# A change to a kernel

A Trainium2 kernel in raw Bass. Each change is traced through the code before it is run; then its result is given, and at the end why.

## The inputs

From the reference program:

~~~python
kernel_name = 'mk_flamingo_gated_d1_seqx_r4_bbd7c3'
~~~

The reference program's inputs, by name, type and shape:

~~~text
x: float32 [8, 256, 256]
ctx_1024: float32 [8, 120, 256]
g_xattn: float32 [1]
g_ffn: float32 [1]
L0_xattn_Wq: float32 [256, 256]
L0_xattn_bq: float32 [256]
L0_xattn_Wk: float32 [256, 256]
L0_xattn_bk: float32 [256]
L0_xattn_Wv: float32 [256, 256]
L0_xattn_bv: float32 [256]
L0_ffn_router_w: float32 [8, 256]
L0_ffn_gate_w: float32 [8, 704, 256]
L0_ffn_up_w: float32 [8, 704, 256]
L0_ffn_down_w: float32 [8, 256, 704]
~~~

## The kernel

This version passes the check below. Parts that the changes do not touch are left out, as marked.

~~~python
from contextlib import ExitStack
import concourse.bass as bass
from concourse import mybir
F32 = mybir.dt.float32
F32R = mybir.dt.float32r
BF16 = mybir.dt.bfloat16
I32 = mybir.dt.int32
U32 = mybir.dt.uint32
ALU = mybir.AluOpType
ACT = mybir.ActivationFunctionType
AX_X = mybir.AxisListType.X
P = 128
B, S, H = 8, 256, 256
K = 120
N = B * S
E, I = 8, 704
C = H // P
TB = S // P
# ... lines 19 to 25 stand in the diff
LAST = I - (CI - 1) * P
HALF = I // 2
GU = C * 2 * I
SIDE = I + LAST
ROW = SIDE + I
SPLIT = 3
THIRD = 4
RAW = 2
G = 336
BL = (G + P - 1) // P
BLOCK = tuple(min(P, G - P * k) for k in range(BL))
SIZES = (2 * P, 2 * P + 16, G)
FULL = BL - 1
MORE = (N - 1) // G
NP = E + MORE
NT = E * BL
NX = MORE * BL
# ... lines 43 to 49 left out
def flamingo_moe(nc, x, ctxT, g_x, g_f, WqT, WkT, Wv, bv, WrT, Wgu, Wd, WdL, out):
    with ExitStack() as stack:
        def sb(name, shape, dt=F32):
            return stack.enter_context(nc.sbuf_tensor(name, shape, dt))
        def sem(name):
            return stack.enter_context(nc.semaphore(name))
        rows = nc.dram_tensor("x1_rows", (N + 1, H), F32, kind="Internal").ap()
        raw_gu = sb("raw_gu", [P, RAW, GU])
        both = sb("both", [P, C * B * K + CI * H])
        ctx_sb = both[:, 0:C * B * K].rearrange("p (c n) -> p c n", c=C)
        raw_d = both[:, C * B * K - CI * H:].rearrange("p (r c n) -> p r c n", r=2, c=CI)
        wgu = sb("wgu", [P, SPLIT * 2 * C * ROW + LAST], F32R)
        wd = sb("wd", [P, SPLIT, CI, 2, H], F32R)
# ... lines 63 to 71 left out
        tri = sb("tri", [P, P], BF16)
        ones_b = sb("ones_b", [P, P], BF16)
        iota_p = sb("iota_p", [P, 1])
        iota_lo = sb("iota_lo", [P, P], BF16)
# ... lines 76 to 81 stand in the diff
        A = sb("A", [P, C, B, K + E])
        V_all = sb("V_all", [P, B * H])
        xin = sb("xin", [P, NTOK, H])
        mv1 = sb("mv1", [P, NTOK, 2])
        rs1 = sb("rs1", [P, NTOK])
        nm1 = sb("nm1", [P, NTOK])
        nwt = sb("nwt", [P, 3, NT])
# ... lines 89 to 93 left out
        cnt = sb("cnt", [P, 4, E])
        over = sb("over", [P, 1])
        slot = sb("slot", [P, NTOK])
        base = sb("base", [P, NTOK])
        slot_i = sb("slot_i", [P, 3, NTOK], I32)
        used = sb("used", [P, 1], I32)
        tokens = sb("tokens", [P, E], I32)
        r3 = sb("r3", [P, NTOK, 3, 2], BF16)
        picked = sb("picked", [P, 2, NT])
        stat = sb("stat", [P, 2, NT])
        table = sb("table", [P, NT], I32)
# ... lines 105 to 107 left out
        with ExitStack() as early:
# ... lines 109 to 116 left out
            x1 = sb_early("x1", [P, 2, TB, H])
# ... lines 118 to 122 left out
        def part(room, start, *dims):
            size = 1
            for d in dims:
                size *= d
            names = " ".join("abc"[:len(dims)])
            view = room[:, start:start + size]
            if len(dims) > 1:
                view = view.rearrange(f"p ({names}) -> p {names}", **dict(zip("abc", dims)))
            return view, start + size
        quiet = x1[:, 0, 0, :].bitcast(BF16)
        free_c = both[:, 0:C * B * K]
        def sorting(columns):
            ohhi, _ = part(free_c[:, 0:NTOK * columns // 2].bitcast(BF16), 0, NTOK, columns)
            at = NTOK * columns // 2
            ohlo, _ = part(free_c[:, at:at + NTOK * P // 2].bitcast(BF16), 0, NTOK, P)
            at += NTOK * P // 2
            uv, _ = part(free_c[:, at:at + NTOK * columns].bitcast(BF16), 0, NTOK, 2 * columns)
            return ohhi, ohlo, uv
        def raw_of(j, c):
            return raw_gu[:, j % RAW, 2 * I * c:2 * I * (c + 1)].rearrange("p (o s n) -> p s o n", o=2, s=2)
        def start_of(j, w_part, c):
            return ((j % SPLIT * 2 + w_part) * C + c) * ROW
        def halves(j, w_part, c):
            start = start_of(j, w_part, c)
            both_sides = wgu[:, start:start + 2 * SIDE].rearrange("p (s i) -> p s i", s=2)
            return both_sides[:, :, 0:I].rearrange("p s (o n) -> p s o n", o=2)
        def tails(j, w_part):
            start = start_of(j, w_part, 0)
            return wgu[:, start:start + C * ROW].rearrange("p (c n) -> p c n", c=C)[:, :, I:SIDE]
        def raw_tails(j):
            return raw_gu[:, j % RAW].rearrange("p (c n) -> p c n", c=C)[:, :, 2 * I - LAST:2 * I]
# ... lines 154 to 156 left out
        ohhi, ohlo, uv = sorting(NT)
        ohhi_x, ohlo_x, uv_x = sorting(NX)
        V, at = part(V_all, 0, SLOTS, W)
        prob, at = part(V_all, at, 2 * TB, KB)
        sr, at = part(V_all, at, NTOK, E)
        vr, at = part(V_all, at, NTOK, E)
        mean_w, at = part(V_all, at, P)
        rsel, _ = part(V_all[:, 0:NTOK * 3 * NT].bitcast(BF16), 0, NTOK, 6 * NT)
        sg, _ = part(V_all, NTOK * 3 * NT, 2, G)
        free_m = MT[:].rearrange("p c n -> p (c n)")
        lg, at = part(free_m, 0, NTOK, E)
        top, at = part(free_m, at, NTOK, E)
# ... lines 169 to 175 stand in the diff
        unread = xn[:, 0]
        sums = sum2[:, 0]
        off = sum2[:, 1]
        free_q = wqT[:].rearrange("p c n -> p (c n)")
        rk, at = part(free_q, 0, NTOK, E)
        rem, at = part(free_q, at, NTOK, 2, 2)
        beyond, at = part(free_q, at, E, MORE)
        xg, at = part(free_x, 0, SEATS * BL, H)
        xh, at = part(free_a, 0, BL, H)
        slot_f, at = part(free_a, at, NTOK)
        slot_h, _ = part(free_a[:, at:at + NTOK // 2].bitcast(BF16), 0, NTOK)
        at += NTOK // 2
        apart, at = part(free_a, at, THIRD, P)
        tabf, at = part(free_a, at, NT)
        tab2, at = part(free_a, at, NT)
        free_r = raw_gu[:, 0, :]
        iota_x, _ = part(free_r[:, 0:NX * NTOK // 2].bitcast(BF16), 0, NTOK, NX)
        at = NX * NTOK // 2
        past, at = part(free_r, at, NTOK, MORE)
        turns, at = part(free_r, at, NTOK)
        own, at = part(free_r, at, NTOK, E)
        place, at = part(free_r, at, NTOK)
        away, at = part(free_r, at, NTOK)
        far, at = part(free_r, at, NTOK)
        far_h, _ = part(free_r[:, at:at + NTOK // 2].bitcast(BF16), 0, NTOK)
        at += NTOK // 2
        rsel_x, _ = part(free_r[:, at:at + NTOK * 3 * NX].bitcast(BF16), 0, NTOK, 6 * NX)
        at += NTOK * 3 * NX
        tabx, at = part(free_r, at, 2, NX)
        iota_k, at = part(free_r, at, MORE, 1)
        done, at = part(free_r, at, MORE, E)
        ends, at = part(free_r, at, 3, E)
        ex_f, at = part(free_r, at, MORE)
        def seat(j, k):
            return xg[0:BLOCK[k], (j % SEATS) * BL + k, :]
        def index(j, k):
            if j < E:
                return table[0:BLOCK[k], BL * j + k:BL * j + k + 1]
            return table_x[0:BLOCK[k], BL * (j - E) + k:BL * (j - E) + k + 1]
        def moment(j, k, n):
            if j < E:
                return stat[0:BLOCK[k], n, BL * j + k:BL * j + k + 1]
            return stat_x[0:BLOCK[k], n, BL * (j - E) + k:BL * (j - E) + k + 1]
        ps = stack.enter_context(nc.psum_tensor("ps", [P, 8, 512], F32))
        d_x = [sem(f"d_x{i}") for i in range(B)]
        d_wv, d_bv, d_wr, d_g = sem("d_wv"), sem("d_bv"), sem("d_wr"), sem("d_g")
        d_ctx = [sem("d_ctx0"), sem("d_ctx1")]
# ... lines 223 to 229 stand in the diff
        t_v, v_v = sem("t_v"), sem("v_v")
        t_a, a_a = sem("t_a"), sem("a_a")
        v_wqx, t_wqbk = sem("v_wqx"), sem("t_wqbk")
        v_chain, v_quiet = sem("v_chain"), sem("v_quiet")
# ... lines 234 to 237 left out
        v_x1, v_aggr, a_sum, a_var = sem("v_x1"), sem("v_aggr"), sem("a_sum"), sem("a_var")
        d_row = [sem("d_row0"), sem("d_row1")]
        d_zrow = sem("d_zrow")
# ... lines 241 to 246 left out
        v_rsel, t_stat, v_stat = sem("v_rsel"), sem("t_stat"), sem("v_stat")
        v_sort = sem("v_sort")
        t_rk, v_lo, t_tab, v_tab = sem("t_rk"), sem("v_lo"), sem("t_tab"), sem("v_tab")
        d_gath = [[sem(f"d_gath{r}_{k}") for k in range(FULL)] for r in range(SEATS)]
# ... lines 251 to 255 left out
        t_gu, a_sg, v_h = sem("t_gu"), sem("a_sg"), sem("v_h")
        a_hT, v_hT = sem("a_hT"), sem("v_hT")
        t_y, v_out, t_y3, v_out3 = sem("t_y"), sem("v_out"), sem("t_y3"), sem("v_out3")
        v_used, v_over, p_more, v_more, t_more, v_where = sem("v_used"), sem("v_over"), sem("p_more"), sem("v_more"), sem("t_more"), sem("v_where")
# ... lines 260 to 270 stand in the diff
            else:
                eng.wait_ge(p_ld, j + 1 if j < SPLIT else j - (E - SPLIT) + 1)
        def load_of(j):
            return (j, 1) if j < E else (E + (j - E) % RAW, (j - E) // RAW + 1)
# ... lines 275 to 284 left out
        def count(eng, j):
            return eng.value_load(tokens[0:1, j:j + 1], min_val=0, max_val=N) if j < E else None
# ... lines 287 to 300 left out
        def third(eng, name, n_tokens, run, left_out=None):
# ... lines 302 to 324 left out
        def guess(eng, chain, var, t):
            ve, y = nwt[:, 0, t], nwt[:, 1, t]
            chain(eng.tensor_scalar(ve, var, EPS, None, ALU.add))
            return eng.tensor_scalar(y.bitcast(I32), ve.bitcast(I32), -0.5, float(MAGIC), ALU.mult, ALU.add)
# ... lines 329 to 337 left out
        def newton_fused(eng, chain, mean, rs, nm, t):
            ve, y, a = nwt[:, 0, t], nwt[:, 1, t], nwt[:, 2, t]
            for step in range(3):
                chain(eng.tensor_tensor(a, y, y, ALU.mult))
                chain(eng.scalar_tensor_tensor(out=a, in0=a, scalar=-0.5, in1=ve, op0=ALU.mult, op1=ALU.mult))
                chain(eng.scalar_tensor_tensor(out=rs if step == 2 else y, in0=a, scalar=1.5, in1=y, op0=ALU.add, op1=ALU.mult))
            return eng.scalar_tensor_tensor(out=nm, in0=mean, scalar=-1.0, in1=rs, op0=ALU.mult, op1=ALU.mult)
        ALL = slice(0, NTOK)
        OWN = 3
        FIRST, HERE = slice(0, 2 * TB), slice(2 * TB, TB * (OWN + 1))
        AWAY = slice(TB * (OWN + 1), NTOK)
# ... lines 349 to 353 left out
        def _(sp):
            def ap(t, c):
                return t.rearrange("(c p) n -> p c n", c=c)
            for c in range(C):
                sp.dma_start(wkT[:, c, :], WkT[P * c:P * c + P, :]).then_inc(d_wq[c], 16)
            xv = x.rearrange("b (t p) h -> b p t h", p=P)
            sp.dma_start(xin[:, 0:TB, :], xv[0]).then_inc(d_x[0], 16)
            sp.dma_start(wv[:, :, 0:H], ap(Wv, C)).then_inc(d_wv, 16)
            for b in range(2, B):
                sp.dma_start(xin[:, TB * b:TB * b + TB, :], xv[b]).then_inc(d_x[b], 16)
                if b == 2:
                    sp.dma_start(wrT[:], ap(WrT, C)).then_inc(d_wr, 16)
                    sp.dma_start(wrl[:], WrT[H - 1:H, :].to_broadcast([P, E])).then_inc(d_wr, 16)
            def load_gu(j, of):
# ... lines 368 to 374 stand in the diff
            def load_d(j, of, tail):
                if j == SPLIT:
                    sp.wait_ge(a_xhT, 1)
                elif j:
                    before = j if j < SPLIT else j - 1
                    if before > HAND_D:
                        sp.wait_ge(a_hd, before - HAND_D)
                    low_d_done(sp, before - 1)
                place = raw_d[:, room_d(j)]
                sp.dma_start(place[:, 0:CI - 1].rearrange("p c n -> p (c n)"), of).then_inc(d_d[load_of(j)[0]], 16)
                for start in (0, LAST):
                    sp.dma_start(place[start:start + LAST, CI - 1, :], tail).then_inc(d_d[load_of(j)[0]], 16)
            load_d(0, Wd[0], WdL[0])
            load_gu(0, Wgu[0])
# ... lines 389 to 394 stand in the diff
                load_gu(e, Wgu[e])
                load_d(e, Wd[e], WdL[e])
            sp.wait_ge(v_used, 1)
            sizes = [count(sp, j) for j in range(E)]
            def run(j):
                if j == E:
                    sp.wait_ge(v_where, 2)
                sp.wait_ge(a_hg, j - RAW + 1 - HAND_GU)
                e = sp.value_load(expert_x[0:1, j - E:j - E + 1], min_val=0, max_val=E - 1)
# ... lines 404 to 406 left out
            surplus(sp, "sp", run)
            def sent(r):
                def both_of(first):
                    third(sp, "sp", sizes[r + SEATS], lambda: sp.wait_ge(d_scat[r], 16 * (first + BL)),
                          lambda: sp.wait_ge(d_scat[r], 16 * (first + FULL)))
                if r + SEATS < E:
                    third(sp, "sp", sizes[r], lambda: both_of(BL), lambda: both_of(FULL))
                else:
                    third(sp, "sp", sizes[r], lambda: sp.wait_ge(d_scat[r], 16 * BL),
                          lambda: sp.wait_ge(d_scat[r], 16 * FULL))
# ... lines 417 to 419 left out
        def _(pool):
# ... lines 421 to 427 left out
            for make in kinds:
                make().then_inc(k_pool, 1)
            fl = dict(allow_small_or_imprecise_dtypes=True)
            pool.wait_ge(k_pool, 5)
            pool.affine_select(out=ident[:], in_=ident[:], compare_op=ALU.not_equal, fill=1.0, base=0,
                               pattern=[[-1, P]], channel_multiplier=1).then_inc(k_pool, 1)
            pool.affine_select(out=tri[:], in_=tri[:], compare_op=ALU.is_gt, fill=0.0, base=0,
                               pattern=[[1, P]], channel_multiplier=-1).then_inc(k_pool, 1)
            pool.iota(iota_p[:], pattern=[[0, 1]], base=0, channel_multiplier=1, **fl).then_inc(k_pool, 1)
# ... lines 437 to 442 stand in the diff
                    pool.wait_ge(a_hg, j + 1 - HAND_GU)
                raw, hi, lo = raw_of(j, c), halves(j, 0, c), halves(j, 1, c)
                for n in range(pieces):
                    where = (slice(None), n // 2, n % 2) if pieces > 1 else slice(None)
                    pool.tensor_tensor(lo[where], raw[where], hi[where].bitcast(F32), ALU.subtract)
                if c == C - 1:
                    pool.tensor_tensor(tails(j, 1), raw_tails(j), tails(j, 0).bitcast(F32), ALU.subtract).then_inc(p_lg, 1)
            def low_gu(j, pieces):
                for c in range(C):
                    low_gu_chunk(j, c, pieces)
            def low_d(j, pieces):
                if j >= HAND_D:
                    pool.wait_ge(a_hd, j + 1 - HAND_D)
                raw = raw_d[:, room_d(j)]
                for c in range(0, CI, CI // pieces):
                    some = slice(c, c + CI // pieces)
                    ins = pool.tensor_tensor(wd[:, j % SPLIT, some, 1, :], raw[:, some, :],
                                             wd[:, j % SPLIT, some, 0, :].bitcast(F32), ALU.subtract)
                ins.then_inc(p_ld, 1)
            linked = [0]
            def link(ins):
                linked[0] += 1
                ins.then_inc(p_chain, 1)
                pool.wait_ge(p_chain, linked[0])
# ... lines 467 to 469 left out
            pool.tensor_scalar(V[96:P], bvb[96:P].unsqueeze(1).to_broadcast([P - 96, SLOTS, W]), tgn[96:P, 0:1], None,
                               ALU.mult).then_inc(p_vb, 1)
# ... lines 472 to 474 left out
            def own_d(e):
                pool.wait_ge(d_d[e], 48)
                link(pool.tensor_copy(wd[:, e % SPLIT, :, 0, :], raw_d[:, room_d(e)]))
                low_d(e, 3)
            def own_gu(e):
                pool.wait_ge(d_gu[e], 16)
                for c in range(C):
                    pool.tensor_copy(halves(e, 0, c), raw_of(e, c))
                link(pool.tensor_copy(tails(e, 0), raw_tails(e)))
                low_gu(e, 4)
# ... lines 485 to 492 stand in the diff
            link(pool.tensor_tensor(rem[:, :, 0], mv2[:], r3[:, :, 0], ALU.subtract))
            link(pool.tensor_copy(r3[:, :, 1], rem[:, :, 0]))
            link(pool.tensor_tensor(rem[:, :, 1], rem[:, :, 0], r3[:, :, 1], ALU.subtract))
            pool.tensor_copy(r3[:, :, 2], rem[:, :, 1]).then_inc(p_r3, 1)
            for par in range(2):
                pool.wait_ge(d_row[par], 16 * (B // 2))
            pool.wait_ge(d_zrow, 16)
            pool.wait_ge(v_tab, 1)
            def fetch(j, k, signal):
                pool.indirect_dma_start(
                    out=seat(j, k), out_offset=None, in_=rows,
                    in_offset=bass.IndirectOffsetOnAxis(ap=index(j, k), axis=0)).then_inc(signal, 16)
            def send(j, k, signal):
# ... lines 506 to 509 left out
                pool.indirect_dma_start(
                    out=out, out_offset=bass.IndirectOffsetOnAxis(ap=index(j, k), axis=0),
                    in_=seat(j, k), in_offset=None, bounds_check=N - 1,
                    oob_is_err=False).then_inc(signal, 16)
            def sent(r):
                def both_of(first):
                    third(pool, "pool", sizes[r + SEATS], lambda: pool.wait_ge(d_scat[r], 16 * (first + BL)),
                          lambda: pool.wait_ge(d_scat[r], 16 * (first + FULL)))
                if r + SEATS < E:
                    third(pool, "pool", sizes[r], lambda: both_of(BL), lambda: both_of(FULL))
                else:
                    third(pool, "pool", sizes[r], lambda: pool.wait_ge(d_scat[r], 16 * BL),
                          lambda: pool.wait_ge(d_scat[r], 16 * FULL))
            def gather_full(j):
                r = j % SEATS
                if j >= SEATS:
                    third(pool, "pool", sizes[j - SEATS], lambda: pool.wait_ge(d_scat[r], 16 * BL),
# ... lines 527 to 529 left out
            def gather_rest(j):
                if j == 0:
                    pool.wait_ge(v_used, 1)
                sizes.append(count(pool, j))
                third(pool, "pool", sizes[j], lambda: fetch(j, FULL, d_rest[j % SEATS]))
            def scatter_full(j):
                for k in range(FULL):
                    send(j, k, d_scat[j % SEATS])
            def scatter_rest(j):
                third(pool, "pool", sizes[j], lambda: send(j, FULL, d_scat[j % SEATS]))
            sizes = []
# ... lines 541 to 546 stand in the diff
            low_d(SPLIT - 1, 1)
            gather_rest(AHEAD)
            for j in range(1, E - AHEAD):
                gather_full(j + AHEAD)
# ... lines 551 to 553 left out
                gather_rest(j + AHEAD)
                scatter_rest(j - 1)
            for j in range(E - AHEAD - 1, E):
                scatter_full(j)
# ... lines 558 to 564 stand in the diff
                    for r in range(SEATS):
                        sent(r)
                if j >= E + SEATS:
                    pool.wait_ge(d_more_out, 16 * BL * (j - SEATS - E + 1))
                for k in range(BL):
                    fetch(j, k, d_more_in)
                low_gu(j, 1)
                low_d(j, 1)
                for k in range(BL):
# ... lines 574 to 576 left out
        def _(act):
            rv = rows[0:N].rearrange("(b t p) h -> b p t h", p=P, t=TB)
# ... lines 579 to 586 left out
            act.dma_start(bvb[:, 0:H], bv.to_broadcast([P, H])).then_inc(d_bv, 16)
# ... lines 588 to 594 left out
            def norm1(i):
# ... lines 596 to 601 left out
                for k in range(TB):
                    t = TB * i + k
                    ins = act.activation(xn[:, i % 2, k, 0:H - 1], xin[:, t, 0:H - 1], ACT.Identity,
                                         scale=rs1[:, t:t + 1], bias=nm1[:, t:t + 1])
                ins.then_inc(a_xn, 1)
            def scored(q):
                n, m = q // 2, q % 2
                act.wait_ge(t_a, q + 1)
# ... lines 610 to 616 left out
            def exps(i):
                act.wait_ge(v_max, i + 1)
                if i >= 2:
                    act.wait_ge(t_t2, i - 1)
                    act.wait_ge(v_x1, i - 1)
                for k in range(TB):
                    t, at = TB * i + k, TB * (i % 2) + k
                    ins = act.activation(prob[:, at, 0:K], scores_of(i)[:, k, 0:K], ACT.Exp, scale=-1.0,
                                         bias=negmax[:, t:t + 1], accum_out=prob[:, at, K:KB])
                ins.then_inc(a_exp, 1)
            def turned2(i):
# ... lines 628 to 630 left out
                act.activation(pT[:], ps[0:KB, 3, 0:S], ACT.Copy).then_inc(a_pT, 1)
# ... lines 632 to 639 left out
            def high_gu(j, part, parts):
                c = part * C // parts
                some = slice(None) if parts == C else slice(part % 2, part % 2 + 1)
                high(raw_of(j, c)[:, some], halves(j, 0, c)[:, some])
                if part == parts - 1:
                    high(raw_tails(j), tails(j, 0)).then_inc(a_hg, 1)
            def high_d(j, part, parts):
                size = CI // parts
                some = slice(size * part, size * (part + 1))
# ... lines 649 to 651 left out
            def statistics(i):
                n, t = 3 * (i - B + 2), slice(TB * i, TB * i + TB)
                act.wait_ge(v_x1, i + 1)
                if n:
                    act.wait_ge(a_var, 1)
                for k in range(TB):
                    ins = act.activation(unread[:, k, :], x1[:, i % 2, k, :], ACT.Identity, accum_out=sums[:, k:k + 1])
                ins.then_inc(a_sum, 1)
# ... lines 660 to 663 left out
                for k in range(TB):
                    ins = act.activation(unread[:, k, :], x1[:, i % 2, k, :], ACT.Square, bias=off[:, k:k + 1], accum_out=sums[:, k:k + 1])
                ins.then_inc(a_sum, 1)
# ... lines 667 to 683 left out
            act.activation(tg[:], ps[:, 7, 0:2], ACT.Tanh, scale=float(H)).then_inc(a_tg, 1)
# ... lines 685 to 696 left out
            for i in range(B):
                turned2(i)
                if i:
                    act.wait_ge(v_x1, i)
                    act.dma_start(rv[i - 1], x1[:, (i - 1) % 2]).then_inc(d_row[(i - 1) % 2], 16)
                if i + 3 < B:
                    norm1(i + 3)
                if i + 1 < B:
                    exps(i + 1)
# ... lines 706 to 714 stand in the diff
                act.activation(apart[:, t, :], iota_lo[:], ACT.Abs, scale=-1.0, bias=slot_f[:, t:t + 1]).then_inc(a_off, 1)
            for t in range(THIRD):
                act.wait_ge(a_off, t + 1)
                ins = act.activation(ohlo[:, t, :], apart[:, t, :], ACT.Relu, scale=-1.0, bias=1.0)
            ins.then_inc(a_lo, 1)
            split_first_gu(1)
            act.wait_ge(d_d[SPLIT - 1], 48)
            high_d(SPLIT - 1, 0, 1)
            split_first_gu(SPLIT - 1)
            def gathered(j, k):
# ... lines 725 to 728 left out
                if j >= E:
                    act.wait_ge(d_more_in, 16 * BL * (j - E + 1))
# ... lines 731 to 734 left out
                else:
                    third(act, "act", sizes[j - SEATS], lambda: act.wait_ge(d_rest[j % SEATS], 32),
# ... lines 737 to 768 left out
            def split_gu(j):
                act.wait_ge(d_gu[load_of(j)[0]], 16 * load_of(j)[1])
                act.wait_ge(t_gu, 2 * CI * (j - SPLIT + 1))
                for n in range(4):
                    high_gu(j, n, 4)
            def split_d(j, n):
                if n == 0:
                    act.wait_ge(d_d[load_of(j)[0]], 48 * load_of(j)[1])
                    act.wait_ge(t_y, FULL * (j - SPLIT + 1))
                    act.wait_ge(t_y3, j - SPLIT + 1)
# ... lines 779 to 785 left out
            act.wait_ge(v_used, 1)
            sizes = [count(act, 0)]
            act.wait_ge(v_stat, 1)
# ... lines 789 to 818 left out
            def run(j):
# ... lines 820 to 831 left out
                act.wait_ge(d_more_out, 16 * BL * (j - E + 1))
            surplus(act, "act", run)
        @block.tensor
        def _(pe):
# ... lines 836 to 845 left out
            def score_weights(q):
# ... lines 847 to 853 left out
                last.then_inc(t_a, 1)
            def router_mean():
                pe.wait_ge(d_wr, 32)
                pe.wait_ge(k_pool, 5)
# ... lines 858 to 861 left out
            def turn_wv():
                pe.wait_ge(d_wv, 16)
                pe.wait_ge(k_pool, 6)
# ... lines 865 to 947 left out
            def spread_gates():
                pe.wait_ge(d_g, 32)
                pe.wait_ge(k_pool, 5)
                pe.matmul(ps[:, 7, 0:2], mean_w[0:1, :], gates[0:1, :], start=True, stop=True).then_inc(t_tg, 1)
            query_bias()
            for _ in range(5):
                pe.matmul(ps[:, 7, 0:2 * H], quiet[:, 0:P], quiet[:], start=True, stop=True)
            turn_wv()
# ... lines 956 to 962 stand in the diff
            pe.wait_ge(a_a, 2)
            scores(0)
            turn_bv()
# ... lines 966 to 972 left out
            for i in range(B):
                turn2(i)
                if i + 1 < B:
                    scores(i + 1)
                if i + 2 < B:
                    turn1(i + 2)
                values(i)
                if i + 1 < B:
                    context(i + 1)
# ... lines 982 to 988 stand in the diff
            for t in range(NTOK):
                last = pe.matmul(ps[:, 0, E * (t + 1):E * (NTOK + 1)].rearrange("p (t e) -> p t e", e=E), ones_b[:],
# ... lines 991 to 1013 stand in the diff
                for k in range(FULL):
                    pe.wait_ge(a_xh, FULL * j + k + 1)
                    for c in range(C):
# ... lines 1017 to 1053 left out
            def down(j, n_tokens):
# ... lines 1055 to 1058 left out
                def add(k, s):
                    i = ORDER[s]
                    some = slice(P * k, P * k + BLOCK[k])
                    pairs = [(2 * i, 0), (2 * i, 1), (2 * i + 1, 0)] if i < CI - 1 else [(2 * i, 0), (2 * i, 1)]
                    for n, (h_part, w_part) in enumerate(pairs):
                        last = pe.matmul(y_of(j, k), hT[:, h_part, some], wd[:, j % SPLIT, i, w_part, :],
# ... lines 1065 to 1067 left out
                for k in range(FULL):
                    for s in range(CI - 1):
                        if k == 0:
                            pe.wait_ge(v_hT, CI * j + s + 1)
                        add(k, s)
                    if j == E - 1:
                        pe.wait_ge(v_hT, CI * j + CI)
                        add(k, CI - 1).then_inc(t_y, 1)
                if j != E - 1:
                    pe.wait_ge(v_hT, CI * j + CI)
                    for k in range(FULL):
                        add(k, CI - 1).then_inc(t_y, 1)
                def last_block():
                    if j + 1 < E:
                        pe.wait_ge(v_xhT3, j + 2)
                    for s in range(CI):
                        last = add(FULL, s)
# ... lines 1085 to 1092 stand in the diff
                sizes.append(count(pe, j + 2))
                if j + 1 < E:
                    turn_x(j + 1, sizes[j + 1])
                down(j, sizes[j])
            def run(j):
                if j == E:
# ... lines 1099 to 1101 left out
                                         start=(t == 0), stop=(t == NTOK - 1))
                    for t in range(NTOK):
                        last = pe.matmul(ps[:, 3, 0:6 * NX], ohlo_x[:, t, :], rsel_x[:, t, :],
                                         start=(t == 0), stop=(t == NTOK - 1))
# ... lines 1106 to 1112 stand in the diff
                down(j, None)
            surplus(pe, "pe", run)
        @block.vector
        def _(dve):
            chained = [0]
            def link(ins):
                chained[0] += 1
                ins.then_inc(v_chain, 1)
                dve.wait_ge(v_chain, chained[0])
            def measured(lo, hi):
                for b in range(lo, hi):
                    dve.wait_ge(d_x[b], 16)
                    for k in range(TB):
                        ins = dve.bn_stats(st1[:, TB * b + k, :], xin[:, TB * b + k, :])
                return ins
            def moments(t):
                for n in range(t.start, t.stop):
                    ins = dve.bn_aggr(mv1[:, n, :], st1[:, n, :])
                return ins
            def scales(t, chain):
                link(guess(dve, link, mv1[:, t, 1], t))
                newton_fused(dve, chain, mv1[:, t, 0], rs1[:, t], nm1[:, t], t).then_inc(v_st1, 1)
# ... lines 1135 to 1137 left out
            dve.tensor_tensor(wqx[:, :, 0:H - 1], wqT[:, :, 0:H - 1], wqT[:, :, H - 1:H].to_broadcast([P, C, H - 1]),
                              ALU.subtract).then_inc(v_wqx, 1)
# ... lines 1140 to 1143 left out
            def context(i):
                dve.wait_ge(t_v, i + 1)
                dve.tensor_scalar(V[0:K, i % SLOTS, :], ps[0:K, 6, 0:W], tgn[0:K, 0:1], None, ALU.mult).then_inc(v_v, 1)
            def minima(i):
                dve.wait_ge(t_s, i + 1)
                dve.tensor_copy(sr[:, TB * i:TB * i + TB, :], scores_of(i)[:, :, K:K + E])
                dve.tensor_reduce(negmax[:, TB * i:TB * i + TB], scores_of(i)[:, :, 0:K], AX_X, ALU.min).then_inc(v_max, 1)
# ... lines 1151 to 1154 left out
            def residual(i):
                dve.wait_ge(t_pv, i + 1)
                if i >= 2:
                    dve.wait_ge(d_row[i % 2], 16 * (i // 2))
                for k in range(TB):
                    t = TB * i + k
                    ins = dve.scalar_tensor_tensor(out=x1[:, i % 2, k, :], in0=ps[:, 4 + k, 0:H],
                                                   scalar=rsum[:, t:t + 1], in1=xin[:, t, :],
                                                   op0=ALU.mult, op1=ALU.add)
                ins.then_inc(v_x1, 1)
            def statistics(i, k):
                dve.bn_stats(st2[:, TB * i + k, :], x1[:, i % 2, k, :]).then_inc(v_chain, 1)
                chained[0] += 1
            def moments2(i):
                dve.wait_ge(v_chain, chained[0])
                for k in range(TB):
                    ins = dve.bn_aggr(mv2[:, TB * i + k, :], st2[:, TB * i + k, :])
                ins.then_inc(v_aggr, 1)
            def router_part(i):
                dve.tensor_copy(vr[:, TB * i:TB * i + TB, :], ps[:, 4:4 + TB, H:W]).then_inc(v_vr, 1)
            def logits(t, values):
                dims = [P, t.stop - t.start, E]
# ... lines 1177 to 1179 left out
            def link_across(ins):
                chained[0] += 1
                ins.then_inc(v_chain, 1)
# ... lines 1183 to 1190 left out
                dve.wait_ge(v_chain, chained[0])
# ... lines 1192 to 1194 left out
            dims = [P, C, B, E]
            dve.tensor_tensor(A[:, :, :, K:K + E], wrT[:].unsqueeze(2).to_broadcast(dims),
                              wrl[:].unsqueeze(1).unsqueeze(1).to_broadcast(dims), ALU.subtract).then_inc(v_ax, 1)
# ... lines 1198 to 1200 left out
            for c in range(C):
                ins = dve.tensor_tensor(wrc[:, c, :], wrT[:, c, :], ps[:, 6, 8:8 + E], ALU.subtract)
            ins.then_inc(v_wrc, 1)
            scales(HERE, link_across)
            dve.wait_ge(v_st1, 2)
            link(moments(AWAY))
            guess(dve, link, mv1[:, AWAY, 1], AWAY).then_inc(v_guess1, 1)
# ... lines 1208 to 1214 stand in the diff
                residual(i)
                router_part(i)
                context(i + 1)
                if i < B - 2:
                    dve.wait_ge(v_x1, i + 1)
# ... lines 1220 to 1223 left out
            sums(B - 1)
            link(dve.tensor_tensor(scale[:], rsum[:], rs1[:], ALU.mult))
            dve.wait_ge(v_max, B)
            dve.wait_ge(v_vr, B - 1)
            EARLY, LATE = slice(0, NTOK - TB), slice(NTOK - TB, NTOK)
            logits(EARLY, vr[:, EARLY])
            dve.wait_ge(t_pv, B)
            logits(LATE, ps[:, 4:4 + TB, H:W])
            dims = [P, NTOK, E]
            link(dve.tensor_reduce(best[:], lg[:], AX_X, ALU.max))
            link(dve.tensor_tensor(top[:], lg[:], best[:].unsqueeze(2).to_broadcast(dims), ALU.is_equal))
            link(dve.tensor_tensor(top[:], top[:], iota_w[:].to_broadcast(dims), ALU.mult))
            link(dve.tensor_reduce(first[:], top[:], AX_X, ALU.max))
            dve.tensor_tensor(oh[:, 0:NTOK, :], iota_w[:].to_broadcast(dims), first[:].unsqueeze(2).to_broadcast(dims),
                              ALU.is_equal).then_inc(v_sort, 1)
            dve.tensor_scalar(base[:], first[:], -float(N), float(E * N), ALU.mult, ALU.add)
            residual(B - 1)
            dve.wait_ge(v_sort, 1)
            dve.wait_ge(t_rk, 1)
            link(dve.tensor_tensor(rk[:], ps[:, 0, 0:NTOK * E].rearrange("p (t e) -> p t e", e=E), oh[:, 0:NTOK, :], ALU.mult))
            link(dve.tensor_reduce(slot[:], rk[:], AX_X, ALU.add))
            link(dve.tensor_tensor(slot_i[:, 0, :], slot[:], base[:], ALU.add))
            dve.tensor_scalar(slot_i[:, 1, :], slot_i[:, 0, :], P - 1, None, ALU.bitwise_and)
            link(dve.tensor_scalar(slot_i[:, 2, :], slot_i[:, 0, :], 7, None, ALU.logical_shift_right))
            dve.tensor_copy(slot_f[:], slot_i[:, 1, :]).then_inc(v_slot, 1)
            dve.tensor_copy(slot_h[:], slot_i[:, 2, :]).then_inc(v_slot, 1)
            dve.wait_ge(v_slot, 1)
# ... lines 1251 to 1274 stand in the diff
            dve.tensor_copy(used[:], over[:]).then_inc(v_over, 1)
            dve.wait_ge(t_stat, 1)
# ... lines 1277 to 1285 stand in the diff
            roots(stat, NT).then_inc(v_stat, 1)
            def turned_x(j):
                dve.wait_ge(a_xhT, j + 1)
                dve.tensor_tensor(xhT[:, j % 2, 1, :, 0:FULL * P], TURNED, xhT[:, j % 2, 0, :, 0:FULL * P].bitcast(F32),
                                  ALU.subtract).then_inc(v_xhT, 1)
            def turned_x3(j, n_tokens):
                def low():
                    dve.wait_ge(a_xhT3, j + 1)
                    dve.tensor_tensor(xhT[:, j % 2, 1, :, REST], TURNED3, xhT[:, j % 2, 0, :, REST].bitcast(F32),
                                      ALU.subtract).then_inc(v_xhT3, 1)
                third(dve, "dve", n_tokens, low, lambda: dve.sem_inc(v_xhT3, 1))
            def gated(q):
# ... lines 1298 to 1300 left out
                if chunk(q) < CI - 1:
                    dve.tensor_tensor(up, sg[:, q % 2, :], up, ALU.mult).then_inc(v_h, 1)
                else:
                    dve.tensor_tensor(up[0:LAST], sg[LAST:P, q % 2, :], up[LAST:P], ALU.mult).then_inc(v_h, 1)
            def low_h(q):
# ... lines 1306 to 1308 left out
                if i < CI - 1:
                    dve.tensor_tensor(hT[:, 2 * i + 1, :], h, hT[:, 2 * i, :].bitcast(F32), ALU.subtract).then_inc(v_hT, 1)
                else:
                    dve.tensor_tensor(hT[LAST:P, PARTS - 1, :], h[0:LAST], hT[0:LAST, PARTS - 1, :].bitcast(F32),
                                      ALU.subtract).then_inc(v_hT, 1)
            def finish(j, n_tokens):
                def add(k):
# ... lines 1316 to 1320 left out
                    return dve.scalar_tensor_tensor(out=seat(j, k), in0=y_of(j, k), scalar=tg[0:size, 1:2], in1=seat(j, k),
                                                    op0=ALU.mult, op1=ALU.add)
                for k in range(FULL):
                    add(k).then_inc(v_out, 1)
                third(dve, "dve", n_tokens, lambda: add(FULL).then_inc(v_out3, 1), lambda: dve.sem_inc(v_out3, 1))
            def low_d(j):
                dve.wait_ge(a_hd, j + 1 - HAND_D)
                raw = raw_d[:, room_d(j)]
                for c in range(0, CI, CI // 2):
                    some = slice(c, c + CI // 2)
                    ins = dve.tensor_tensor(wd[:, j % SPLIT, some, 1, :], raw[:, some, :],
                                            wd[:, j % SPLIT, some, 0, :].bitcast(F32), ALU.subtract)
                ins.then_inc(v_ld, 1)
            def experts(j, n_tokens, n_next):
# ... lines 1335 to 1343 left out
                if j and SPLIT <= j + AHEAD < E:
                    low_d(j + AHEAD)
                finish(j, n_tokens)
# ... lines 1347 to 1364 stand in the diff
            def where():
                dve.wait_ge(p_more, 1)
                dve.wait_ge(p_ld, SPLIT)
                dve.wait_ge(v_ld, E - SPLIT)
                dve.wait_ge(a_hd, E - HAND_D)
                link(dve.tensor_tensor(past[:], slot[:].unsqueeze(2).to_broadcast([P, NTOK, MORE]), bounds[:].to_broadcast([P, NTOK, MORE]), ALU.is_ge))
                link(dve.tensor_reduce(turns[:], past[:], AX_X, ALU.add))
                link(dve.memset(ends[:, 1, :], 0.0))
                link(dve.tensor_tensor_scan(ends[:, 0, :], cnt[:, 1, :], ends[:, 1, :], 0.0, ALU.add, ALU.add))
                link(dve.tensor_tensor(ends[:, 2, :], ends[:, 0, :], cnt[:, 1, :], ALU.subtract))
                link(dve.tensor_tensor(own[:], oh[:, 0:NTOK, :], ends[:, 2:3, :].to_broadcast([P, NTOK, E]), ALU.mult))
                link(dve.tensor_reduce(place[:], own[:], AX_X, ALU.add))
                link(dve.tensor_tensor(place[:], place[:], turns[:], ALU.add))
                link(dve.tensor_scalar(place[:], place[:], -1.0, float(N), ALU.add, ALU.mult))
                link(dve.tensor_scalar(away[:], turns[:], -float(G), None, ALU.mult))
                link(dve.tensor_tensor(place[:], place[:], away[:], ALU.add))
                link(dve.tensor_tensor(place[:], place[:], slot[:], ALU.add))
                link(dve.tensor_scalar(away[:], turns[:], 0.5, float(1 << 20), ALU.is_lt, ALU.mult))
                link(dve.tensor_tensor(slot_i[:, 0, :], place[:], away[:], ALU.add))
# ... lines 1384 to 1389 left out
                dims = [P, NTOK, NX]
# ... lines 1391 to 1393 left out
                spread_rows(ohhi_x, rsel_x, 0, NTOK, NX).then_inc(v_more, 1)
# ... lines 1395 to 1402 left out
                roots(stat_x, NX).then_inc(v_where, 1)
# ... lines 1404 to 1439 left out
~~~

## The check

Each version is built for the chip and then run in the instruction-level simulator with its race detector on. The run must end, and the outputs must be finite and agree with the reference within bounds. A version can fail by a data race, a semaphore race, a deadlock, NaN or inf, wrong values, a read of memory that it has not written, or a refusal by the build. The simulator fills memory that was never written with NaN and refuses most reads of bytes that still belong to an earlier tile.

## Change 1, to the kernel above

~~~diff
--- before.py
+++ after.py
@@ -19,7 +19,7 @@
 KB = K + 1
 W = H + E
 SLOTS = 4
-FIRST_ROWS = 12
+ROWS = (6, 12)
 HAND_GU, HAND_D = 1, 2
 NTOK = N // P
 CI = (I + P - 1) // P
@@ -76,6 +76,7 @@
         iota_t = sb("iota_t", [P, NTOK, 1], BF16)
         iota_w = sb("iota_w", [P, 1, E])
         bounds = sb("bounds", [P, 1, MORE])
+        iota_hi = sb("iota_hi", [P, 1, NT], BF16)
         MT = sb("MT", [P, C, H])
         negc = sb("negc", [P, C])
         wqbk = sb("wqbk", [P, C])
@@ -169,7 +170,6 @@
         scale, at = part(free_m, at, NTOK)
         best, at = part(free_m, at, NTOK)
         first, at = part(free_m, at, NTOK)
-        iota_hi, _ = part(free_m[:, at:at + NT * NTOK // 2].bitcast(BF16), 0, NTOK, NT)
         early_w = raw_gu[:, 1, :]
         wkT, at = part(early_w, 0, C, H + 1)
         wvT, at = part(early_w, at, C, H + P)
@@ -223,7 +223,7 @@
         d_wq = [sem(f"d_wq{c}") for c in range(C)]
         d_gu, d_d = [sem(f"d_gu{j}") for j in range(E + RAW)], [sem(f"d_d{j}") for j in range(E + RAW)]
         a_hg, a_hd = sem("a_hg"), sem("a_hd")
-        p_lg, v_lg, p_ld, v_ld = sem("p_lg"), sem("v_lg"), sem("p_ld"), sem("v_ld")
+        p_lg, p_ld, v_ld = sem("p_lg"), sem("p_ld"), sem("v_ld")
         k_pool = sem("k_pool")
         a_tg, t_tg = sem("a_tg"), sem("t_tg")
         t_mt, a_neg, a_mt, a_wqbk = sem("t_mt"), sem("a_neg"), sem("a_mt"), sem("a_wqbk")
@@ -260,11 +260,6 @@
         idle = sem("idle")
         def room_d(j):
             return 1 if j < SPLIT else (j + 1) % 2
-        def low_gu_done(eng, j):
-            if j == 1:
-                eng.wait_ge(v_lg, 1)
-            else:
-                eng.wait_ge(p_lg, j if j else 1)
         def low_d_done(eng, j):
             if SPLIT <= j < E:
                 eng.wait_ge(v_ld, j - SPLIT + 1)
@@ -368,7 +363,7 @@
                 if j >= RAW:
                     if j - RAW >= HAND_GU:
                         sp.wait_ge(a_hg, j - RAW + 1 - HAND_GU)
-                    low_gu_done(sp, j - RAW)
+                    sp.wait_ge(p_lg, j - RAW + 1)
                 elif j == 1:
                     sp.wait_ge(t_u, 2)
                 sp.dma_start(raw_gu[:, j % RAW], of).then_inc(d_gu[load_of(j)[0]], 16)
@@ -389,6 +384,10 @@
             load_gu(1, Wgu[1])
             for e in range(1, SPLIT):
                 load_d(e, Wd[e], WdL[e])
+                if e == SPLIT - 1:
+                    sp.wait_ge(v_x1, B)
+                    sp.dma_start(rows[N - S:N].rearrange("(t p) h -> p t h", p=P), x1[:, (B - 1) % 2]).then_inc(d_row[(B - 1) % 2], 16)
+                    sp.dma_start(rows[N:N + 1, :], x1[0:1, (B - 1) % 2, 0, :]).then_inc(d_zrow, 16)
                 load_gu(e + 1, Wgu[e + 1])
             load_d(SPLIT, Wd[SPLIT], WdL[SPLIT])
             for e in range(SPLIT + 1, E):
@@ -437,6 +436,7 @@
             pool.iota(iota_lo[:], pattern=[[1, P]], base=0, channel_multiplier=0, **fl).then_inc(k_pool, 1)
             pool.iota(iota_w[:].rearrange("p a b -> p (a b)"), pattern=[[-1, E]], base=E, channel_multiplier=0, **fl).then_inc(k_pool, 1)
             pool.iota(iota_t[:].rearrange("p a b -> p (a b)"), pattern=[[1, NTOK]], base=-NTOK, channel_multiplier=0, **fl).then_inc(k_pool, 1)
+            pool.iota(iota_hi[:].rearrange("p a (e k) -> p (a e) k", e=E), pattern=[[NTOK, E], [1, BL]], base=0, channel_multiplier=0, **fl).then_inc(k_pool, 1)
             pool.iota(bounds[:].rearrange("p a b -> p (a b)"), pattern=[[G, MORE]], base=G, channel_multiplier=0, **fl).then_inc(k_pool, 1)
             def low_gu_chunk(j, c, pieces):
                 if j >= HAND_GU:
@@ -485,8 +485,6 @@
             own_d(0)
             own_gu(0)
             own_d(1)
-            pool.wait_ge(t_a, 4)
-            pool.iota(iota_hi.rearrange("p t (e k) -> p t e k", e=E), pattern=[[0, NTOK], [NTOK, E], [1, BL]], base=0, channel_multiplier=0, **fl).then_inc(k_pool, 1)
             pool.wait_ge(v_aggr, B - 2)
             pool.wait_ge(a_var, 2)
             link(pool.tensor_copy(r3[:, :, 0], mv2[:]))
@@ -541,6 +539,7 @@
             for j in range(AHEAD):
                 gather_full(j)
                 gather_rest(j)
+            low_gu(1, 1)
             low_gu_chunk(SPLIT - 1, 0, 1)
             low_gu_chunk(SPLIT - 1, 1, 1)
             gather_full(AHEAD)
@@ -558,7 +557,7 @@
                 scatter_rest(j)
             def run(j):
                 if j == E:
-                    pool.wait_ge(p_lg, E - 1)
+                    pool.wait_ge(p_lg, E)
                     pool.iota(iota_x[:].rearrange("p t (e k) -> p t e k", e=MORE), pattern=[[0, NTOK], [NTOK, MORE], [1, BL]], base=0, channel_multiplier=0, **fl)
                     pool.iota(iota_k[:].rearrange("p a b -> p (a b)"), pattern=[[1, MORE]], base=0, channel_multiplier=0, **fl).then_inc(p_more, 1)
                     pool.wait_ge(v_where, 1)
@@ -706,9 +705,6 @@
                 if i + 2 < B:
                     turned1(i + 2)
             statistics(B - 2)
-            act.wait_ge(v_x1, B)
-            act.dma_start(rv[B - 1], x1[:, (B - 1) % 2]).then_inc(d_row[(B - 1) % 2], 16)
-            act.dma_start(rows[N:N + 1, :], x1[0:1, (B - 1) % 2, 0, :]).then_inc(d_zrow, 16)
             statistics(B - 1)
             act.wait_ge(v_slot, 1)
             for t in range(THIRD):
@@ -956,7 +952,7 @@
             score_weights(0)
             score_weights(1)
             router_mean()
-            pe.wait_ge(k_pool, 12)
+            pe.wait_ge(k_pool, 13)
             pe.wait_ge(a_a, 1)
             turn1(0)
             spread_gates()
@@ -982,7 +978,7 @@
             def spin(n):
                 for _ in range(n):
                     pe.matmul(ps[:, 1, 0:P], ones_b[:], tri[:], start=True, stop=True)
-            spin(54)
+            spin(36)
             pe.wait_ge(v_sort, 1)
             pe.matmul(ps[:, 0, 0:(NTOK + 1) * E], tri[:], oh[:].rearrange("p t e -> p (t e)"), start=True, stop=False,
                       skip_group_check=True)
@@ -991,23 +987,23 @@
                                  oh[:, t:t + 1, :].to_broadcast([P, NTOK - t, E]), start=False, stop=(t == NTOK - 1),
                                  skip_group_check=True)
             last.then_inc(t_rk, 1)
-            spin(104)
+            spin(80)
             pe.wait_ge(v_lo, 1)
             pe.wait_ge(a_lo, 1)
             for t in range(NTOK):
                 last = pe.matmul(ps[:, 2, 0:2 * NT], ohlo[:, t, :], uv[:, t, :],
                                  start=(t == 0), stop=(t == NTOK - 1))
             last.then_inc(t_tab, 1)
-            pe.wait_ge(v_used, 1)
-            sizes = [count(pe, 0), count(pe, 1)]
             pe.wait_ge(v_rsel, 1)
             for t in range(NTOK):
-                if t == FIRST_ROWS:
-                    pe.wait_ge(v_rsel, 2)
+                if t in ROWS:
+                    pe.wait_ge(v_rsel, 2 + ROWS.index(t))
                 last = pe.matmul(ps[:, 3, 0:6 * NT], ohlo[:, t, :], rsel[:, t, :],
                                  start=(t == 0), stop=(t == NTOK - 1))
             last.then_inc(t_stat, 1)
-            spin(50)
+            spin(56)
+            pe.wait_ge(v_used, 1)
+            sizes = [count(pe, 0), count(pe, 1)]
             def turn_x(j, n_tokens):
                 if j:
                     pe.wait_ge(v_xhT, j)
@@ -1085,8 +1081,9 @@
                     last.then_inc(t_y3, 1)
                 third(pe, "pe", n_tokens, last_block, lambda: pe.sem_inc(t_y3, 1))
             turn_x(0, sizes[0])
+            spin(16)
             for j in range(E):
-                low_gu_done(pe, j)
+                pe.wait_ge(p_lg, j + 1)
                 pe.wait_ge(v_xhT, j + 1)
                 for s in range(CI):
                     sized(pe, "pe", sizes[j], lambda n: up(j, s, n))
@@ -1106,7 +1103,7 @@
                     last.then_inc(t_more, 1)
                     pe.wait_ge(v_where, 2)
                 turn_x(j, None)
-                low_gu_done(pe, j)
+                pe.wait_ge(p_lg, j + 1)
                 pe.wait_ge(v_xhT, j + 1)
                 for s in range(CI):
                     up(j, s, G)
@@ -1208,7 +1205,7 @@
             dve.wait_ge(a_tg, 2)
             dve.wait_ge(p_vb, 1)
             context(0)
-            dve.wait_ge(k_pool, 12)
+            dve.wait_ge(k_pool, 13)
             minima(1)
             for i in range(B - 1):
                 sums(i)
@@ -1251,24 +1248,28 @@
             for t in range(THIRD, NTOK):
                 dve.tensor_scalar(ohlo[:, t, :], iota_lo[:], slot_f[:, t:t + 1], None, ALU.is_equal)
             dve.wait_ge(v_slot, 2)
-            dve.wait_ge(k_pool, 13)
             dims = [P, NTOK, NT]
-            link(dve.tensor_tensor(ohhi[:], iota_hi, slot_h[:].unsqueeze(2).to_broadcast(dims), ALU.is_equal))
+            link(dve.tensor_tensor(ohhi[:], iota_hi[:].to_broadcast(dims), slot_h[:].unsqueeze(2).to_broadcast(dims), ALU.is_equal))
             dve.tensor_tensor(uv[:, :, 0:NT], ohhi[:], iota_t[:].to_broadcast(dims), ALU.mult)
             dve.tensor_scalar(uv[:, :, NT:2 * NT], ohhi[:], iota_p[:, 0:1], None, ALU.mult).then_inc(v_lo, 1)
-            dve.tensor_copy(tokens[:], ps[:, 0, NTOK * E:(NTOK + 1) * E]).then_inc(v_used, 1)
-            dve.tensor_copy(cnt[:, 0, :], ps[:, 0, NTOK * E:(NTOK + 1) * E])
             def spread_rows(mask, out, lo, hi, n):
                 dims = [P, hi - lo, 6, n]
                 return dve.tensor_tensor(out[:, lo:hi].rearrange("p t (a n) -> p t a n", a=6), mask[:, lo:hi].unsqueeze(2).to_broadcast(dims),
                                          r3[:].rearrange("p t a b -> p t (a b)")[:, lo:hi].unsqueeze(3).to_broadcast(dims), ALU.mult)
             dve.wait_ge(p_r3, 1)
-            spread_rows(ohhi, rsel, 0, FIRST_ROWS, NT).then_inc(v_rsel, 1)
+            spread_rows(ohhi, rsel, 0, ROWS[0], NT).then_inc(v_rsel, 1)
             dve.wait_ge(t_tab, 1)
-            link(dve.tensor_scalar(tabf[:], ps[:, 2, 0:NT], float(P), float(N), ALU.mult, ALU.add))
-            link(dve.tensor_tensor(tab2[:], tabf[:], ps[:, 2, NT:2 * NT], ALU.add))
+            dve.tensor_scalar(tabf[:], ps[:, 2, 0:NT], float(P), float(N), ALU.mult, ALU.add).then_inc(v_chain, 1)
+            chained[0] += 1
+            dve.tensor_copy(tokens[:], ps[:, 0, NTOK * E:(NTOK + 1) * E]).then_inc(v_used, 1)
+            dve.wait_ge(v_chain, chained[0])
+            dve.tensor_tensor(tab2[:], tabf[:], ps[:, 2, NT:2 * NT], ALU.add).then_inc(v_chain, 1)
+            chained[0] += 1
+            dve.tensor_copy(cnt[:, 0, :], ps[:, 0, NTOK * E:(NTOK + 1) * E])
+            dve.wait_ge(v_chain, chained[0])
             dve.tensor_copy(table[:], tab2[:]).then_inc(v_tab, 1)
-            spread_rows(ohhi, rsel, FIRST_ROWS, NTOK, NT).then_inc(v_rsel, 1)
+            spread_rows(ohhi, rsel, ROWS[0], ROWS[1], NT).then_inc(v_rsel, 1)
+            spread_rows(ohhi, rsel, ROWS[1], NTOK, NT).then_inc(v_rsel, 1)
             link(dve.tensor_tensor(beyond[:], cnt[:, 0, :].unsqueeze(2).to_broadcast([P, E, MORE]), bounds[:].to_broadcast([P, E, MORE]), ALU.is_gt))
             link(dve.tensor_reduce(cnt[:, 1, :], beyond[:], AX_X, ALU.add))
             link(dve.tensor_reduce(over[:], cnt[:, 1, :], AX_X, ALU.add))
@@ -1277,9 +1278,7 @@
             def roots(out, n):
                 flat = picked[:, :, 0:n]
                 parts = ps[:, 3, 0:6 * n].rearrange("p (s a n) -> p s a n", s=3, a=2)
-                link(dve.tensor_copy(flat, parts[:, 2]))
-                link(dve.tensor_tensor(flat, parts[:, 1], flat, ALU.add))
-                link(dve.tensor_tensor(flat, parts[:, 0], flat, ALU.add))
+                link(dve.tensor_reduce(flat, parts.rearrange("p s a n -> p a n s"), AX_X, ALU.add))
                 some = slice(0, n)
                 link(guess(dve, link, picked[:, 1, some], some))
                 return newton_fused(dve, link, picked[:, 0, some], out[:, 0, :], out[:, 1, :], some)
@@ -1347,18 +1346,9 @@
             for par in range(2):
                 dve.wait_ge(d_row[par], 16 * (B // 2))
             dve.wait_ge(d_zrow, 16)
-            def low_gu(j, c):
-                raw, hi, lo = raw_of(j, c), halves(j, 0, c), halves(j, 1, c)
-                ins = dve.tensor_tensor(lo, raw, hi.bitcast(F32), ALU.subtract)
-                if c == C - 1:
-                    ins = dve.tensor_tensor(tails(j, 1), raw_tails(j), tails(j, 0).bitcast(F32), ALU.subtract)
-                    ins.then_inc(v_lg, 1)
             sizes = [count(dve, 0), count(dve, 1)]
-            dve.wait_ge(a_hg, 1)
-            low_gu(1, 0)
             turned_x(0)
             turned_x3(0, sizes[0])
-            low_gu(1, 1)
             for j in range(E):
                 experts(j, sizes[j], sizes[j + 1])
                 sizes.append(count(dve, j + 2))
~~~

### Trace

1. The diff, in order.
- `FIRST_ROWS` becomes `ROWS = (6, 12)`.
- `iota_hi` moves from MT's tail to its own bf16 tile [P, 1, NT].
- `v_lg` and `low_gu_done` go; sp and PE wait on `p_lg` instead.
- The last `rows` store and the zero row move from act to sp (`d_row[1]`, `d_zrow`, x1).
- The pool `iota_hi` moves before `bounds`; its `t_a` wait goes; `k_pool` waits 12 become 13.
- Pool gains `low_gu(1, 1)`; DVE loses its version; the pool surplus wait becomes `p_lg` E.
- PE spins change, `v_rsel` has three steps, the `v_used` wait moves later, and `spin(16)` follows `turn_x(0)`.
- DVE moves the `tokens` and `cnt` copies between the table instructions, with hand-counted `v_chain` increments.
- `roots` uses one reduction.

2. Constants: G=336, BL=3, E=8, NT=24, NTOK=16, MORE=6, CI=6. The tile `iota_hi` adds 48 bytes per partition. Its pattern gives 16e+k. On the slot side, base is 2048e and the shift by 7 gives 16e+k as well, at most 114, exact in bf16. Shapes [P,1,24] and [P,16,1] broadcast to [P,16,24]. The values match.

3. Is `iota_hi` written before it is read? Pool increments `k_pool` to 5, then ident 6, tri 7, iota_p 8, iota_lo 9, iota_w 10, iota_t 11, iota_hi 12, bounds 13. DVE waits `k_pool, 13` before `minima(1)`, long before `ohhi`. The removed wait of 13 is covered by that one.

4. Does removing `pool.wait_ge(t_a, 4)` expose `rem`, which lies in wqT? Pool still waits `v_aggr, B - 2`. DVE reaches those increments through residuals, which wait `t_pv`, and PE issues those products after the score weights. The order is kept transitively.

5. Is the count of `p_lg` right? `own_gu(0)` gives 1, `low_gu(1, 1)` gives 2, and the chunks of expert 2 give 3 at c = 1. PE waits j+1: 1, 2, ..., 8. sp's `load_gu(3)` waits `a_hg` 1 and `p_lg` 2; `load_gu(8)` waits 7. Pool's `low_gu(1, 1)` waits `a_hg` 1, which act's `split_first_gu(1)` supplies. Each number names the right expert.

6. Can sp now form a cycle? Before the stores come `load_gu(2)`, needing `p_lg` 1, and `load_d(2)`, needing expert 1's low part; `own_gu(0)` and `own_d(1)` supply both before any gather. Then sp waits `v_x1` 8, from `residual(7)`, which needs no later load. Pool's gathers need `d_row` 64 and `d_zrow` 16, both issued before sp blocks in `load_gu(3)`. No cycle appears.

7. Can sp's increment of `d_row[1]` meet a wait meant for act's? Act sends rows 1, 3, 5 for 48. `residual(7)` waits 48 before raising `v_x1` to 8, and sp waits for that 8. The fourth increment is therefore ordered after the first three. The slice `rows[N - S:N]` is the same 256 rows as `rv[7]`. Pool and DVE wait for 64 and for `d_zrow` before x1's space can be reused.

8. `v_rsel`: DVE raises it after tokens 0 to 5, 6 to 11 and 12 to 15. PE waits 1 at t=0, 2 at t=6, 3 at t=12. Bank 0's count columns are read by the `tokens` and `cnt` copies, both ahead of `v_rsel` 3, so PE cannot rewrite bank 0 before they finish. Meanwhile PE uses banks 1, 2 and 3. DVE reads bank 2 only after `t_tab`.

9. `spin(16)` writes bank 1 after `turn_x(0)`. The bank of TURNED is in left-out lines, so this stays undecided.

10. `roots`: the view [P, 2, n, 3] is one PSUM input reduced on X over s; the sums are the same three terms. It is legal and small in rounding.

11. Now the DVE chain. Let c be `chained[0]` on entry. `tabf` increments `v_chain` to c+1; the `tokens` copy raises `v_used`; `dve.wait_ge(v_chain, chained[0])` waits c+1; `tab2` reads `tabf`, ordered, and increments to c+2. Then `dve.tensor_copy(cnt[:, 0, :], ...)` is issued with no increment. The next wait is c+2, met by `tab2`, which precedes the `cnt` copy. The `table` copy reads `tab2`, ordered.

12. Who orders `cnt[:, 0, :]` before its reader? After the `table` copy come `spread_rows(6, 12)` and `spread_rows(12, 16)`, each with an increment of `v_rsel` and no wait by DVE. Next is `link(dve.tensor_tensor(beyond[:], cnt[:, 0, :]...))`. `link` puts its wait after the instruction. So from the write of `cnt` to its read DVE passes no wait that a completion at or after the copy satisfies: the last one was c+2, already met by an earlier instruction.

13. Did another wait cover it earlier? In the old text the copy stood before `link(tabf)`, whose increment comes from an instruction later than the copy, and DVE waited for it. That cover is gone. Is same-engine order enough? The Trainium skill's VectorE page says the drain after an instruction does not make a same-engine read after write safe, though it also measured one intervening instruction as removing the stale read. Three instructions intervene here, so stale values on silicon are unlikely, but the check demands an explicit order. The kernel's own DVE waits on its own distant results, `dve.wait_ge(v_max, B)` and `dve.wait_ge(v_vr, B - 1)` before `logits`, show that distance alone is not relied upon.

14. Other reads in this stretch: `ohhi` is behind a link, r3 behind `p_r3`, and `cnt[:, 1, :]` behind links. Only `cnt[:, 0, :]` is open.

15. Weighing: load order, the `p_lg` numbering and the moved stores close. The `cnt` copy to `beyond` pair is unordered by any semaphore on every schedule, so the race detector is expected to report it when DVE issues `beyond`. The undecided bank of step 9 would fall in the same class. The forecast is a data race.

Verdict before the run: it fails with a data race (chance of passing: 14 in 100).

### Result

The version failed with a data race.

~~~text
RaceCondition: Single-core race (core 0)
READ(cnt) without proper synchronization with prior op WRITE(cnt) which is DVE instruction #182, but this READ is only synchronized with DVE instructions through #181.
Prior Instruction I-7615 : DVE TensorCopy out=[dt.float32@cnt_set:[[32, 128], [1, 8]]] in=[dt.float32@ps_set+128:[[4096, 128], [1, 8]]] 
Current Instruction I-7620 : DVE TensorTensor out=[dt.float32@wqT_set+192:[[514, 128], [1, 48]]] in=[dt.float32@cnt_set:[[32, 128], [1, 8], [0, 6]], dt.float32@bounds_set:[[6, 128], [0, 8], [1, 6]]] op=AluOpType.is_gt  update:S[v_chain]++1
~~~

## Trying a fix

Step 12 found it: DVE instruction #182 is the `cnt` copy, which increments nothing; the wait at c+2 reaches only `tab2`, #181; the READ is `beyond`. The copy must enter the `v_chain` count that the wait before `table` already uses.

~~~diff
--- before.py
+++ after.py
@@ -1266,5 +1266,6 @@
             dve.tensor_tensor(tab2[:], tabf[:], ps[:, 2, NT:2 * NT], ALU.add).then_inc(v_chain, 1)
             chained[0] += 1
-            dve.tensor_copy(cnt[:, 0, :], ps[:, 0, NTOK * E:(NTOK + 1) * E])
+            dve.tensor_copy(cnt[:, 0, :], ps[:, 0, NTOK * E:(NTOK + 1) * E]).then_inc(v_chain, 1)
+            chained[0] += 1
             dve.wait_ge(v_chain, chained[0])
             dve.tensor_copy(table[:], tab2[:]).then_inc(v_tab, 1)
~~~

The wait before the `table` copy becomes c+3. It needs both `tab2` and the `cnt` copy, so `beyond` reads settled values. Later waits follow `chained[0]`, so no count is left short, and no memory is added. The copy waits for nothing new, so no cycle forms. What remains is a second fault hidden by the first, chiefly the bank of `spin(16)` left undecided in step 9. A pass is likelier than not. Chance of passing: 77 in 100.

The patched version passed the check.

The pass confirms that `beyond` is now ordered; the patched version was not run on a chip. The patch cures the fault and keeps the whole change, but the `table` copy, which does not use `cnt`, now waits for it too. "The copy must enter the `v_chain` count" is too strong: put before `tab2`, the copy needs no increment of its own, since the wait for `tab2` would cover it.

## Why change 1 failed

The deciding rule comes from the check's message: a DVE read needs a wait or an explicit drain that proves its DVE producer finished. An increment by the producer or by a later DVE compute instruction gives that proof; one by an earlier instruction does not. Before the change the `cnt` copy stood ahead of the linked write of `tabf`, so the wait in that `link` covered the read in `beyond`.

On a chip harm is unlikely. The Trainium skill's VectorE page says the drain makes no same-engine read after write safe, but measured that one intervening DVE instruction removed the stale read in its cases; here three intervene. This kernel was not run on a chip.

The trace in hindsight. The forecast was right, and steps 11 to 13 decided it. Step 2's "at most 114" holds only for `iota_hi`: an expert's slot can reach 2047, so the slot side reaches 16·7+15 = 127, which is still exact in bf16, and its values with k above 2 simply match no entry.

Step 9 left the bank of `TURNED` open because it rests on omitted lines. The failing run stops at `beyond`, but the patched version keeps `spin(16)` after `turn_x(0)` and passes, so the check accepts that place. The same pass supports steps 5 to 8 on `p_lg`, `d_row` and `v_rsel`, as far as the check goes. Step 5's supply of `a_hg` by `split_first_gu(1)` also rests on an omitted body.

To carry over. When a chained link is split into a bare increment and a later wait so that another instruction fits between, check whether that instruction stands before or after the one whose increment meets the wait. If after, its own reader on the same engine still needs a wait or an explicit drain that covers it.
